# A change to a kernel

A Trainium2 kernel in raw Bass. Each change is traced through the code before it is run; then its result is given, and at the end why.

## The inputs

The reference program's inputs, by name, type and shape:

~~~text
x: float32 [50000, 64]
src: int32 [25000]
dst: int32 [25000]
edge_attr_4: float32 [25000, 4]
edge_type_32: int32 [25000]
node_vec: float32 [50000]
L0_gnn_weight: float32 [32, 64, 64]
L0_gnn_E_per_rel: int32 [32]
L1_gnn_W: float32 [64, 64]
L1_gnn_gamma: float32 [64]
L1_gnn_beta: float32 [64]
L2_gnn_We_k: float32 [64, 1, 64]
L2_gnn_We_b: float32 [1, 64]
L2_gnn_Ws_k: float32 [64, 64]
L2_gnn_Ws_b: float32 [64]
L2_gnn_Wr_k: float32 [64, 1, 64]
L2_gnn_Wr_b: float32 [1, 64]
L2_gnn_Wa_k: float32 [64, 1]
L2_gnn_Wa_b: float32 [1]
L3_gnn_W: float32 [64, 64]
L3_gnn_We: float32 [3, 64]
L3_gnn_be: float32 [64]
L3_gnn_Wpre: float32 [192, 64]
L3_gnn_bpre: float32 [64]
L3_gnn_Wpost: float32 [832, 64]
L3_gnn_bpost: float32 [64]
L3_gnn_Wih: float32 [64, 192]
L3_gnn_bih: float32 [192]
L3_gnn_Whh: float32 [64, 192]
L3_gnn_bhh: float32 [192]
~~~

## The kernel

This version passes the check below. Parts that the changes do not touch are left out, as marked.

~~~python
from contextlib import ExitStack
import concourse.bass as bass
from concourse import mybir
F32 = mybir.dt.float32
BF16 = mybir.dt.bfloat16
I32 = mybir.dt.int32
ALU = mybir.AluOpType
ACT = mybir.ActivationFunctionType
AX = mybir.AxisListType
P = 128
D = 64
EPS = 1e-5
LIMIT = 1e38
FAR = float(1 << 20)
def gnn_kernel(nc, x, src, dst, attr, etype, node_vec, w0, w1, gamma, beta,
               we_k, we_b, ws_k, ws_b, wr_k, wr_b, wa_k, wa_b,
               w3, w3e, b3e, wpre, bpre, wpost, bpost, wih, bih, whh, bhh, out, debug=None):
    N = x.shape[0]
    E = src.shape[0]
    PAIR = 8 * P
    HALF = PAIR // 2
    NPAIR = -(-E // PAIR)
    EP = NPAIR * PAIR
    RQ = EP // 256
    NREL = w0.shape[0]
    assert N % (NPAIR * 80) == 0 and NPAIR % 2 == 1 and NREL == 32 and N % 1000 == 0 and RQ <= P
    UNITS = N // 1000
    HIN = 2 * -(-N // 512)
    HP = HIN // 2
    ROUNDS = (NPAIR - 3) // 2
    with ExitStack() as ctx:
        def sb(name, shape, dt=F32):
            return ctx.enter_context(nc.sbuf_tensor(name, shape, dt))
        def dram(name, shape, dt=F32):
            return nc.dram_tensor(name, shape, dt).ap()
        sems = {}
        def sem(name):
            if name not in sems:
                sems[name] = nc.alloc_semaphore(name=name.replace(" ", "_"))
            return sems[name]
        def stage_over():
            nc.clear_and_free_semaphores(list(sems.values()))
            sems.clear()
# ... lines 44 to 50 stand in the diff
            for i in range(2 * ROUNDS, NPAIR):
# ... lines 52 to 57 stand in the diff
        att_d = dram("att_d", (EP, 4))
        same_prev_d = dram("same_prev_d", (EP,), BF16)
        same_next_d = dram("same_next_d", (EP,), BF16)
        thi_d = dram("thi_d", (EP,), BF16)
        tlo_d = dram("tlo_d", (EP,), BF16)
        lim_d = dram("lim_d", (EP,), BF16)
        rcnt_d = dram("rcnt_d", (EP,))
        amp_d = dram("amp_d", (EP,))
        att_amp_d = dram("att_amp_d", (EP,))
        ew_d = dram("ew_d", (EP,))
        comp_d = dram("comp_d", (4, EP))
        where_d = dram("where_d", (HIN * 256, 1), I32)
        ta = dram("ta", (N + EP, D))
        tb = dram("tb", (N + EP, D))
        def flat(t, p):
            return t.rearrange("(p c) -> p c", p=p)
        def edge_rows(t, i):
            return t[N:N + EP, :].rearrange("(a p c) d -> p a (c d)", p=P, c=8)[:, bass.ds(i, 1), :] \
                .rearrange("p a c -> p (a c)")
        def node_rows(t, i):
            return t[0:N, :].rearrange("(a p c) d -> p a (c d)", a=NPAIR, p=80)[:, bass.ds(i, 1), :] \
                .rearrange("p a c -> p (a c)")
        ident = sb("ident", [P, P])
        ones = sb("ones", [P, P])
        XD = sb("XD", [P, NPAIR * 512])
        HH = sb("HH", [P, NPAIR * 512])
        LI = sb("LI", [P, NPAIR, 3, 8], I32)
        IX = sb("IX", [P, NPAIR * 8], I32)
        LASTF = sb("LASTF", [P, NPAIR * 8])
        RCL = sb("RCL", [P, NPAIR * 8])
# ... lines 88 to 90 left out
        (C_EPS, C_NLIM, C_ATT, C_WEB, C_WAB, C_SGN, C_PRE, C_SPRE, C_POST, C_Z, C_R, C_IN, C_HN,
         C_DZ, C_DR, C_DIN, C_AVG, C_RAVG, C_ONE, C_G0, C_G1, C_G2, C_G3, C_L0, C_L1,
         C_EMPTY, C_TWO, C_C) = range(28)
        def col(n, a=0, b=P):
            return cols[a:b, n:n + 1]
        PS = [ctx.enter_context(nc.psum_tensor(f"ps{n}", [P, 512], F32)) for n in range(8)]
        W0S = sb("W0S", [P, 4, 4, D])
# ... lines 98 to 105 left out
        G = [sb(f"G{k}", [P, 8, D]) for k in range(2)]
        XG = [sb(f"XG{k}", [P, 8, D]) for k in range(2)]
        MG = [sb(f"MG{k}", [P, 8], I32) for k in range(2)]
        ST = [sb(f"ST{k}", [P, 2, 8], I32) for k in range(2)]
# ... lines 110 to 115 left out
        TY = [sb(f"TY{k}", [P, 2, 1024], BF16) for k in range(2)]
# ... lines 117 to 120 left out
        def rows(t):
            return t.rearrange("p (c d) -> p c d", d=D)
# ... lines 123 to 126 left out
        with nc.Block() as block:
            @block.gpsimd
            def _(pool):
# ... lines 130 to 132 left out
                nc.gpsimd.memset(ident[:], 0.0).then_inc(sem("ident zero"), 1)
                nc.gpsimd.memset(ones[:], 1.0)
                pool.wait_ge(sem("ident zero"), 1)
                nc.gpsimd.affine_select(out=ident[:], in_=ident[:], compare_op=ALU.not_equal, fill=1.0,
                                        base=0, pattern=[[-1, P]], channel_multiplier=1)
            @block.sync
            def _(sp):
                s = sem("lists copied")
                sp.dma_start(flat(src_d[0:E], 125), flat(src, 125)).then_inc(s, 16)
                sp.dma_start(flat(dst_d[1:E + 1], 125), flat(dst, 125)).then_inc(s, 16)
# ... lines 143 to 180 left out
        halves = (XD, HH)
# ... lines 182 to 196 left out
        with nc.Block() as block:
# ... lines 198 to 223 left out
            def _(act):
                with act.If(act.value_load(unsorted[0:1, 0:1]) != 0):
                    act.wait_ge(sem("lists loaded"), 64)
                    for h in range(2):
                        for n, t in enumerate((*lists, lists[0])):
                            nc.scalar.activation(mixed[h][:, :, n], t[:, h * P:(h + 1) * P], ACT.Copy).then_inc(sem("interleaved"), 1)
                        nc.scalar.activation(mixed_attrs[h], attrs_of[h], ACT.Copy).then_inc(sem("interleaved"), 1)
                    act.wait_ge(sem("sorted loaded"), 32)
                    for h in range(2):
                        for n, t in enumerate(lists):
                            nc.scalar.activation(t[:, h * P:(h + 1) * P], mixed[h][:, :, n], ACT.Copy).then_inc(sem("separated"), 1)
                        nc.scalar.activation(attrs_of[h], mixed_attrs[h], ACT.Copy).then_inc(sem("separated"), 1)
            @block.vector
            def _(dve):
                with dve.If(dve.value_load(unsorted[0:1, 0:1]) != 0):
# ... lines 239 to 243 left out
                    for h in range(2):
                        with dve.Fori(0, COLS // 2) as c:
                            n = c + h * (COLS // 2)
                            here = halves[h][:, bass.ds(c * P, P)]
                            nc.vector.tensor_tensor(mine, here, ident[:], ALU.mult).then_inc(sem("mine"), 1)
# ... lines 249 to 251 left out
                            nc.vector.scalar_tensor_tensor(out=ties, in0=here, scalar=key, in1=earlier,
                                                           op0=ALU.is_equal, op1=ALU.mult).then_inc(sem("ties"), 1)
# ... lines 254 to 268 left out
            def _(pool):
                with pool.If(pool.value_load(unsorted[0:1, 0:1]) != 0):
# ... lines 271 to 274 left out
                    pool.sem_inc(sem("rank free"), 1)
                    pool.wait_ge(sem("records landed"), 32)
                    for h in range(2):
                        with pool.Fori(0, COLS // 2) as c:
                            n = c + h * (COLS // 2)
                            nc.gpsimd.tensor_copy(record, records[h][:, bass.ds(c, 1), :].rearrange("p a k -> p (a k)")).then_inc(sem("record staged"), 1)
                            pool.wait_ge(sem("record staged"), n + 1)
                            pool.wait_ge(sem("ranked"), n + 1)
                            pool.sem_inc(sem("record turn"), 1)
                            nc.gpsimd.indirect_dma_start(sorted_d, bass.IndirectOffsetOnAxis(ap=rank_i, axis=0), record, None).then_inc(sem("record moved"), 16)
                            pool.wait_ge(sem("record moved"), 16 * n + 16)
                            pool.sem_inc(sem("rank free"), 1)
                    pool.sem_inc(sem("records moved"), 1)
# ... lines 288 to 312 left out
        with nc.Block() as block:
# ... lines 314 to 322 left out
                sp.wait_ge(sem("flags"), 10)
# ... lines 324 to 341 left out
            def _(dve):
                dve.wait_ge(sem("rows loaded"), 96)
                f = sem("flags")
# ... lines 345 to 400 left out
                def turned(n, half):
# ... lines 402 to 431 left out
                pe.wait_ge(sem("flags"), 10)
# ... lines 433 to 498 left out
        HOT_LO = [TY[k][:].rearrange("p a (b l) -> p (a b) l", l=256) for k in range(2)]
# ... lines 500 to 502 left out
        upto, before = words(G[1])[:, 0:P], words(G[1])[0:HP, P:P + HP]
# ... lines 504 to 507 left out
        with nc.Block() as block:
# ... lines 509 to 526 left out
            def _(sp):
# ... lines 528 to 531 left out
                for a in range(2):
                    sp.dma_start(flat(where_d[a * HP * 256:(a + 1) * HP * 256, :].rearrange("n o -> (n o)"), HP),
                                 where_i[:, a * 256:(a + 1) * 256]).then_inc(sem("where written"), 16)
                sp.wait_ge(sem("where written"), 32)
# ... lines 536 to 541 left out
            def _(pe):
                for i in range(NPAIR):
                    pe.wait_ge(sem("hot"), 16 * i + 16)
                    for c in range(8):
                        for a in range(2):
                            ins = nc.tensor.matmul(PS[6 + a][:, 0:HIN], HOT_LO[i % 2][:, c, a * P:(a + 1) * P], hot_hi(i % 2, c),
                                                   start=(i + c == 0), stop=(i == NPAIR - 1 and c == 7))
                    ins.then_inc(sem("counted"), 1)
                pe.wait_ge(sem("orders"), 2)
                pe.wait_ge(sem("histogram"), 2)
                for hf in range(2):
# ... lines 553 to 560 left out
                    nc.tensor.transpose(PS[3][0:HP, o + P:o + 2 * P], high, ident[:]).then_inc(sem("cumulated"), 1)
# ... lines 562 to 569 left out
                nc.tensor.transpose(PS[0][0:D, 192:196], t_e3[:], ident[0:4, 0:4]).then_inc(sem("products"), 1)
# ... lines 571 to 574 left out
                nc.tensor.matmul(PS[1][:, 384:385], t_ws2[:], t_web[:], start=True, stop=True).then_inc(sem("products"), 1)
                pe.wait_ge(sem("factors"), 2)
                nc.tensor.transpose(PS[2][0:D, 0:64], t_w3p[:, 128:192], i64).then_inc(sem("products"), 1)
                pe.wait_ge(sem("factors"), 3)
                nc.tensor.matmul(PS[3][0:D, 0:192], t_ut, t_wih[:], start=True, stop=True).then_inc(sem("products"), 1)
# ... lines 580 to 582 left out
                nc.tensor.matmul(PS[5][:, 0:1], ident[:], t_bias[:, 0:1], start=True, stop=True).then_inc(sem("products"), 1)
# ... lines 584 to 589 left out
            def _(dve):
# ... lines 591 to 599 left out
                for h in range(2):
                    for k in range(4):
                        nc.vector.memset(col(C_G0 + k, h * D, (h + 1) * D), float(2 * k + h)).then_inc(sem("constants"), 1)
                    for m in range(2):
                        nc.vector.memset(col(C_L0 + m, h * D, (h + 1) * D), float(2 * m + h)).then_inc(sem("constants"), 1)
# ... lines 605 to 614 left out
                for i in range(NPAIR):
                    if i >= 2:
                        dve.wait_ge(sem("counted"), i - 1)
                    for c in range(8):
                        n = 8 * i + c
                        nc.vector.tensor_scalar(HOT_LO[i % 2][:, c, :], numbers, lo_f[:, n:n + 1], None, ALU.is_equal).then_inc(sem("hot"), 1)
                        nc.vector.tensor_scalar(hot_hi(i % 2, c), numbers[:, 0:HIN], hi_f[:, n:n + 1], None, ALU.is_equal).then_inc(sem("hot"), 1)
                dve.wait_ge(sem("counted"), NPAIR)
# ... lines 623 to 655 left out
                dve.wait_ge(sem("products"), 1)
# ... lines 657 to 667 left out
                dve.wait_ge(sem("products"), 2)
                nc.vector.tensor_copy(t_w3p, PS[1][0:D, 64:256]).then_inc(f, 1)
                dve.wait_ge(sem("products cleared"), 13)
                for h in range(2):
                    q = slice(h * D, (h + 1) * D)
                    i64 = ident[q, q]
# ... lines 674 to 700 left out
                dve.wait_ge(sem("products"), 3)
                nc.vector.tensor_copy(t_ut, PS[2][0:D, 0:64]).then_inc(f, 1)
                dve.wait_ge(sem("products"), 4)
                nc.vector.tensor_copy(t_gin, PS[3][0:D, 0:192]).then_inc(b, 1)
                dve.wait_ge(sem("products"), 5)
# ... lines 706 to 719 left out
        FL = [sb(f"FL{k}", [P, 512], BF16) for k in range(2)]
        S = sb("S", [P, 512])
        CR = sb("CR", [P, 2])
        MASKED = [[big[2 * h + k // 2][:, (k % 2) * 512:(k % 2 + 1) * 512] for k in range(4)] for h in range(2)]
        CHOSEN = [[big[4 + h][:, m * 512:(m + 1) * 512] for m in range(2)] for h in range(2)]
        def load_flags(sp, t, flags, i, name):
            for h in range(2):
                sp.dma_start(t[h * D:(h + 1) * D, :],
                             flags[bass.ds(i * PAIR + h * HALF, HALF)].rearrange("(o c) -> o c", o=1)
                             .broadcast_to([D, HALF])).then_inc(sem(name), 16)
        def ln_sum(dve, t, k, name, i, bias=False):
            v = t
            if bias:
                nc.vector.tensor_tensor(Y[k][:], t, bcd(CB[:]), ALU.add).then_inc(sem(name + " y"), 1)
                dve.wait_ge(sem(name + " y"), i + 1)
                v = Y[k][:]
            nc.vector.tensor_reduce(SM[k][:, 0, :], v, AX.X, ALU.add).then_inc(sem(name + " sum"), 1)
            dve.wait_ge(sem(name + " sum"), i + 1)
            nc.vector.scalar_tensor_tensor(out=XC[k][:], in0=bc8(SM[k][:, 0, :]), scalar=-1.0 / D, in1=v,
                                           op0=ALU.mult, op1=ALU.add).then_inc(sem(name + " centred"), 1)
        def ln_square(act, k, name, i):
            act.wait_ge(sem(name + " centred"), i + 1)
            nc.scalar.activation(SQ[k][:], XC[k][:], ACT.Square).then_inc(sem(name + " squares"), 1)
        def ln_var(dve, k, name, i):
            dve.wait_ge(sem(name + " squares"), i + 1)
            nc.vector.tensor_reduce(SM[k][:, 1, :], SQ[k][:], AX.X, ALU.add).then_inc(sem(name + " var"), 1)
        def ln_rstd(act, k, name, i):
            act.wait_ge(sem(name + " var"), i + 1)
            nc.scalar.activation(SM[k][:, 2, :], SM[k][:, 1, :], ACT.Ln, scale=1.0 / D, bias=col(C_EPS)).then_inc(sem(name + " log"), 1)
            act.wait_ge(sem(name + " log"), i + 1)
            nc.scalar.activation(SM[k][:, 3, :], SM[k][:, 2, :], ACT.Exp, scale=-0.5).then_inc(sem(name + " rstd"), 1)
        def ln_out(dve, k, name, i, twice=False):
            dve.wait_ge(sem(name + " rstd"), i + 1)
            for c in range(2 if twice else 1):
                nc.vector.scalar_tensor_tensor(out=H[k][:, :, c, :] if twice else H[k][:].rearrange("p a b d -> p (a b d)")[:, 0:512].rearrange("p (c d) -> p c d", d=D),
                                               in0=XC[k][:], scalar=0.0, in1=bc8(SM[k][:, 3, :]),
                                               op0=ALU.max, op1=ALU.mult).then_inc(sem(name + " h"), 1)
        def hrow(k, j):
            return H[k][:].rearrange("p a b d -> p (a b d)")[:, j * P:(j + 1) * P]
        def scan_pair(dve, out, flags, data, carry, name, n):
            for h in range(2):
                q = slice(h * D, (h + 1) * D)
                o = slice((1 - h) * D, (2 - h) * D)
                nc.vector.tensor_tensor_scan(out[q, :], flags[q, :], data[q, :], carry[q, 0:1], ALU.mult, ALU.add).then_inc(sem(name), 1)
                dve.wait_ge(sem(name), n + 2 * h + 1)
                nc.vector.tensor_copy(carry[o, 0:1], out[q, 511:512]).then_inc(sem(name), 1)
                dve.wait_ge(sem(name), n + 2 * h + 2)
        with nc.Block() as block:
# ... lines 768 to 878 stand in the diff
        RU = [big[k][:, 512:1024] for k in range(2)]
        H2 = [big[2 + k][:, 0:512] for k in range(2)]
        def gather_stage(act, i, k, name):
            nc.scalar.activation(ST[k][:, 0, :], IX[:, bass.ds(i * 8, 8)], ACT.Copy).then_inc(sem(name + " staged"), 1)
        def gather(pool, i, k, name, table):
            pool.wait_ge(sem(name + " staged"), i + 1)
            pool.sem_inc(sem(name + " turn"), 1)
            for c in range(8):
                nc.gpsimd.indirect_dma_start(G[k][:, c, :], None, table, bass.IndirectOffsetOnAxis(ap=ST[k][:, 0, c:c + 1], axis=0)).then_inc(sem(f"{name} landed {k}"), 16)
        def turn_rows(pe, k, i, name, out):
            for j in range(4):
                ins = nc.tensor.transpose(out[:, j * P:(j + 1) * P], hrow(k, j), ident[:])
            ins.then_inc(sem(name + " turned"), 1)
        with nc.Block() as block:
            @block.gpsimd
            def _(pool):
                def find(i, k):
                    pool.wait_ge(sem("l1 sources"), i + 1)
                    pool.sem_inc(sem("l1 find turn"), 1)
                    for c in range(8):
                        nc.gpsimd.indirect_dma_start(MG[k][:, c:c + 1], None, where_d, bass.IndirectOffsetOnAxis(ap=ST[k][:, 1, c:c + 1], axis=0)).then_inc(sem(f"l1 found {k}"), 16)
                find(0, 0)
                find(1, 1)
                def body(i, r, k):
                    gather(pool, i, k, "l1", ta)
                    if exists(i + 2):
                        find(i + 2, k)
                rounds(pool, body)
            @block.sync
            def _(sp):
                load_flags(sp, FL[0], same_prev_d, 0, "l1 flags landed 0")
                load_flags(sp, FL[1], same_prev_d, 1, "l1 flags landed 1")
                def body(i, r, k):
                    if exists(i + 2):
                        sp.wait_ge(sem("l1 scanned"), 4 * i + 4)
                        load_flags(sp, FL[k], same_prev_d, i + 2, f"l1 flags landed {k}")
                rounds(sp, body)
            @block.scalar
            def _(act):
                load_log_exp(act)
                def sources(i, k):
                    nc.scalar.activation(ST[k][:, 1, :], LI[:, bass.ds(i, 1), 0, :].rearrange("p a c -> p (a c)"), ACT.Copy).then_inc(sem("l1 sources"), 1)
                def found(i, n, k):
                    act.wait_ge(sem(f"l1 found {k}"), 128 * n + 128)
                    nc.scalar.activation(IX[:, bass.ds(i * 8, 8)], MG[k][:], ACT.Copy).then_inc(sem("l1 found kept"), 1)
                    nc.scalar.activation(ST[k][:, 0, :], MG[k][:], ACT.Copy).then_inc(sem("l1 staged"), 1)
                sources(0, 0)
                sources(1, 1)
                found(0, 0, 0)
                sources(2, 0)
                found(1, 0, 1)
                ln_square(act, 0, "l1", 0)
                ln_rstd(act, 0, "l1", 0)
                def body(i, r, k):
                    if exists(i + 3):
                        sources(i + 3, 1 - k)
                    if exists(i + 2):
                        found(i + 2, r + 1, k)
                    if exists(i + 1):
                        ln_square(act, 1 - k, "l1", i + 1)
                        ln_rstd(act, 1 - k, "l1", i + 1)
                    act.wait_ge(sem("l1 u"), i + 1)
                    nc.scalar.activation(rows(EX[k]), U[k], ACT.Exp).then_inc(sem("l1 exp"), 1)
                    act.wait_ge(sem("l1 elu"), i + 1)
                    nc.scalar.activation(H2[k], HH[:, bass.ds(i * 512, 512)], ACT.Square).then_inc(sem("l1 squared"), 1)
                rounds(act, body)
            @block.tensor
            def _(pe):
                def total(ps, rhs, first, last):
                    return nc.tensor.matmul(ps[:], ones[:], rhs, start=first, stop=last, skip_group_check=True)
                pe.wait_ge(sem("l1 zeros"), 1)
                total(PS[4], H2[0], True, False)
                total(PS[5], H2[0], True, False).then_inc(sem("l1 sums open"), 1)
                def body(i, r, k):
                    pe.wait_ge(sem("l1 h"), i + 1)
                    turn_rows(pe, k, i, "l1", PS[0])
                    pe.wait_ge(sem("l1 scanned"), 4 * i + 4)
                    for j in range(4):
                        ins = nc.tensor.matmul(PS[1][:, j * P:(j + 1) * P], S[:, j * P:(j + 1) * P], bd["w1"][:], start=True, stop=True)
                    ins.then_inc(sem("l1 products"), 1)
                    last = isinstance(i, int) and i == NPAIR - 1
                    pe.wait_ge(sem("l1 elu"), i + 1)
                    total(PS[4], HH[:, bass.ds(i * 512, 512)], False, last)
                    pe.wait_ge(sem("l1 squared"), i + 1)
                    total(PS[5], H2[k], False, last).then_inc(sem("l1 summed"), 1)
                rounds(pe, body)
            @block.vector
            def _(dve):
                nc.vector.memset(CR[:], 0.0).then_inc(sem("l1 carry clear"), 1)
                nc.vector.memset(H2[0], 0.0).then_inc(sem("l1 zeros"), 1)
                dve.wait_ge(sem("l1 landed 0"), 128)
                ln_sum(dve, G[0][:], 0, "l1", 0)
                ln_var(dve, 0, "l1", 0)
                ln_out(dve, 0, "l1", 0)
                dve.wait_ge(sem("l1 sums open"), 1)
                def body(i, r, k):
                    nk, nr = 1 - k, r + k
                    more = exists(i + 1)
                    if more:
                        dve.wait_ge(sem(f"l1 landed {nk}"), 128 * nr + 128)
                        ln_sum(dve, G[nk][:], nk, "l1", i + 1)
                    dve.wait_ge(sem("l1 turned"), i + 1)
                    dve.wait_ge(sem(f"l1 flags landed {k}"), 32 * r + 32)
                    scan_pair(dve, S, FL[k], PS[0], CR, "l1 scanned", 4 * i)
                    if more:
                        ln_var(dve, nk, "l1", i + 1)
                    dve.wait_ge(sem("l1 products"), i + 1)
                    nc.vector.tensor_tensor(U[k], rows(PS[1][:]), bc8(RCL[:, bass.ds(i * 8, 8)]), ALU.mult).then_inc(sem("l1 u"), 1)
                    if more:
                        ln_out(dve, nk, "l1", i + 1)
                    dve.wait_ge(sem("l1 u"), i + 1)
                    nc.vector.tensor_scalar(rows(RU[k]), U[k], 0.0, -1.0, ALU.max, ALU.add).then_inc(sem("l1 relu"), 1)
                    dve.wait_ge(sem("l1 exp"), i + 1)
                    dve.wait_ge(sem("l1 relu"), i + 1)
                    nc.vector.scalar_tensor_tensor(out=HH[:, bass.ds(i * 512, 512)], in0=EX[k], scalar=1.0, in1=RU[k],
                                                   op0=ALU.min, op1=ALU.add).then_inc(sem("l1 elu"), 1)
                rounds(dve, body)
        gb = big[0][:, 0:128]
        bn = big[1][:, 0:64 * 8]
        with nc.Block() as block:
# ... lines 999 to 1010 left out
            def _(pe):
                pe.wait_ge(sem("bn steps"), 9)
                for h in range(2):
                    nc.tensor.matmul(PS[0][h * D:(h + 1) * D, 0:1], CB[0:1, :], ones[0:1, 0:1], start=True, stop=True).then_inc(sem("c turned"), 1)
            @block.vector
            def _(dve):
# ... lines 1017 to 1044 left out
                dve.wait_ge(sem("c turned"), 2)
                nc.vector.tensor_copy(col(C_C), PS[0][:, 0:1])
                dve.wait_ge(q, 9)
        def spread(name, make_z=False):
            stage_over()
            with nc.Block() as block:
                @block.gpsimd
                def _(pool):
                    def body(i, r, k):
                        down = i * -1 + (NPAIR - 1)
                        xd = rows(XD[:, bass.ds(down * 512, 512)])
                        if make_z:
                            nc.gpsimd.tensor_tensor(ZT[:], rows(HH[:, bass.ds(down * 512, 512)]), bcd(AB[:]), ALU.mult).then_inc(sem(name + " ah"), 1)
                            pool.wait_ge(sem(name + " ah"), i + 1)
                            pool.sem_inc(sem(name + " pool turn"), 1)
                            nc.gpsimd.tensor_tensor(xd, xd, ZT[:], ALU.add).then_inc(sem(name + " z"), 1)
                            pool.wait_ge(sem(name + " z"), i + 1)
                        else:
                            pool.wait_ge(sem(name + " y free"), i + 1)
                            pool.sem_inc(sem(name + " pool turn"), 1)
                            nc.gpsimd.tensor_tensor(Y[k][:], xd, bcd(CB[:]), ALU.add).then_inc(sem(name + " y"), 1)
                    if not make_z:
                        pool.sem_inc(sem(name + " y free"), 2)
                    rounds(pool, body)
                @block.sync
                def _(sp):
                    def store(i):
                        down = i * -1 + (NPAIR - 1)
                        sp.wait_ge(sem(name + " z"), i + 1)
                        sp.dma_start(edge_rows(ta, down), XD[:, bass.ds(down * 512, 512)]).then_inc(sem(name + " z written"), 16)
                    load_flags(sp, FL[0], same_next_d, NPAIR - 1, name + " flags landed 0")
                    load_flags(sp, FL[1], same_next_d, NPAIR - 2, name + " flags landed 1")
                    def body(i, r, k):
                        if make_z:
                            store(i)
                        if exists(i + 2):
                            down = i * -1 + (NPAIR - 3)
                            sp.wait_ge(sem(name + " spread"), 4 * i + 4)
                            load_flags(sp, FL[k], same_next_d, down, f"{name} flags landed {k}")
                    rounds(sp, body)
                    if make_z:
                        sp.wait_ge(sem(name + " z written"), 16 * NPAIR)
                @block.scalar
                def _(act):
                    load_log_exp(act)
                    act.sem_inc(sem(name + " kept"), 2)
                    ln_square(act, 0, name, 0)
                    ln_rstd(act, 0, name, 0)
                    def body(i, r, k):
                        down = i * -1 + (NPAIR - 1)
                        if exists(i + 1):
                            ln_square(act, 1 - k, name, i + 1)
                            ln_rstd(act, 1 - k, name, i + 1)
                        act.wait_ge(sem(name + " spread"), 4 * i + 4)
                        nc.scalar.activation(HH[:, bass.ds(down * 512, 512)], big[k][:, 0:512], ACT.Copy).then_inc(sem(name + " kept"), 1)
# ... lines 1100 to 1102 left out
                    def body(i, r, k):
                        pe.wait_ge(sem(name + " h"), i + 1)
                        turn_rows(pe, k, i, name, PS[k])
                    rounds(pe, body)
                @block.vector
                def _(dve):
                    def centre(i, k, at):
                        if make_z:
                            dve.wait_ge(sem(name + " z"), i + 1)
                            ln_sum(dve, rows(XD[:, bass.ds(at, 512)]), k, name, i, bias=True)
                        else:
                            dve.wait_ge(sem(name + " y"), i + 1)
                            ln_sum(dve, Y[k][:], k, name, i)
                            dve.wait_ge(sem(name + " centred"), i + 1)
                            dve.sem_inc(sem(name + " y free"), 1)
# ... lines 1118 to 1127 left out
                    def body(i, r, k):
                        nk = 1 - k
# ... lines 1130 to 1164 left out
        SS = big[7][:].rearrange("p (n c) -> p n c", n=2)
        MSG = XG
        with nc.Block() as block:
# ... lines 1168 to 1171 left out
                def body(i, r, k):
                    if exists(i + 3):
                        gather(pool, i + 3, 1 - k, "l2", ta)
# ... lines 1175 to 1179 left out
                def body(i, r, k):
                    if exists(i + 2):
                        sp.wait_ge(sem("l2 before"), i + 1)
                        load_flags(sp, LIM[k], lim_d, i + 2, f"l2 limits landed {k}")
                    sp.wait_ge(sem("l2 z"), i + 1)
                    sp.dma_start(edge_rows(tb, i), XD[:, bass.ds(i * 512, 512)]).then_inc(sem("l2 rows written"), 16)
# ... lines 1186 to 1232 left out
            def _(pe):
                def products(i, k):
                    pe.wait_ge(sem("l2 h"), i + 1)
                    turn_rows(pe, k, i, "l2", PS[0])
                    hd = HH[:, bass.ds(i * 512, 512)]
                    nc.tensor.matmul(PS[1][:], bd["wr"][:], hd, start=True, stop=False)
                    pe.wait_ge(sem("l2 hs"), i + 1)
                    nc.tensor.matmul(PS[1][:], bd["wews"][:], HS[:], start=False, stop=True)
                    nc.tensor.matmul(PS[2][:], bd["we"][:], HS[:], start=True, stop=True).then_inc(sem("l2 products"), 1)
# ... lines 1242 to 1246 left out
                def body(i, r, k):
                    if exists(i + 1):
                        products(i + 1, 1 - k)
                    pe.wait_ge(sem("l2 summed"), 4 * i + 4)
                    for j in range(4):
                        nc.tensor.transpose(PS[4][:, j * P:(j + 1) * P], SS[:, 0, j * P:(j + 1) * P], ident[:])
                    for j in range(4):
                        ins = nc.tensor.matmul(PS[5][:, 2 * j:2 * j + 2], SS[:, 1, j * P:(j + 1) * P], sel[:], start=True, stop=True)
                    ins.then_inc(sem("l2 back"), 1)
                    if exists(i + 1):
                        logits(i + 1)
                rounds(pe, body)
            @block.vector
            def _(dve):
                def centre(i, n, k):
                    dve.wait_ge(sem(f"l2 landed {k}"), 128 * n + 128)
                    ln_sum(dve, G[k][:], k, "l2", i, bias=True)
# ... lines 1264 to 1334 left out
        FF = TY[0][:, 1, :].bitcast(F32)
        DP = 125
# ... lines 1337 to 1351 left out
        with nc.Block() as block:
# ... lines 1353 to 1361 left out
            def _(sp):
                def load(i, k):
                    sp.dma_start(G[k][0:DP].rearrange("p c d -> p (c d)"), x_u[:, bass.ds(i, 1), :].rearrange("p a c -> p (a c)")).then_inc(sem(f"d landed {k}"), 16)
# ... lines 1365 to 1369 left out
                def body(i, n, j):
                    k = j % 2
                    if unit_exists(i + 4):
                        sp.wait_ge(sem("d y"), i + 3)
                        load(i + 4, k)
                    sp.wait_ge(sem("d o"), i + 1)
                    sp.dma_start(out_u[:, bass.ds(i, 1), :].rearrange("p a c -> p (a c)"), OD[k].rearrange("p c d -> p (c d)")).then_inc(sem(f"d written {k}"), 16)
# ... lines 1377 to 1415 left out
                def body(i, n, j):
                    if unit_exists(i + 3):
                        pool.wait_ge(sem("d o turn"), i + 1)
                        biased(i + 3, n + (j % 2) + 1, (j + 3) % CYCLE)
                    if unit_exists(i + 2):
                        newton(i + 2, j)
# ... lines 1422 to 1437 left out
                def body(i, n, j):
                    k = j % 2
                    act.wait_ge(sem("d n sum"), i + 1)
                    nc.scalar.activation(ND, PS[7][:, 0:DW], ACT.Tanh, bias=col(C_DIN)).then_inc(sem("d n"), 1)
                    if unit_exists(i + 1):
                        ht(i + 1, 1 - k)
                    if unit_exists(i + 2):
                        ln_square(act, k, "d", i + 2)
                    if unit_exists(i + 1):
                        gates(i + 1, 1 - k)
                units(act, body)
            @block.tensor
            def _(pe):
                def start(i, k):
                    pe.wait_ge(sem("d h"), i + 1)
                    for j in range(4):
                        ins = nc.tensor.transpose(PS[1][:, j * DP:(j + 1) * DP], hrow(k, j)[0:DP, :], ident[0:DP, 0:DP])
# ... lines 1455 to 1467 left out
                def body(i, n, j):
# ... lines 1469 to 1472 left out
                    for j in range(4):
                        for t in (ND, FD0):
                            ins = nc.tensor.matmul(PS[0][0:DP, j * P:(j + 1) * P], t[:, j * DP:(j + 1) * DP], ident[:],
# ... lines 1476 to 1481 left out
            def _(dve):
                def centre(i, n, j):
                    k = j % 2
                    dve.wait_ge(sem("d y"), i + 1)
                    nc.vector.tensor_reduce(SM[k][:, 0, :], YD[j], AX.X, ALU.add).then_inc(sem("d sum"), 1)
                    dve.wait_ge(sem("d sum"), i + 1)
                    nc.vector.scalar_tensor_tensor(out=XC[k][:], in0=bc8(SM[k][:, 0, :]), scalar=-1.0 / D, in1=YD[j],
                                                   op0=ALU.mult, op1=ALU.add).then_inc(sem("d centred"), 1)
# ... lines 1490 to 1526 left out
        ZZ = BEFORE
# ... lines 1528 to 1537 left out
        with nc.Block() as block:
# ... lines 1539 to 1654 left out
            def _(pe):
                def dst(i):
# ... lines 1657 to 1666 left out
                def turn(i, k):
                    pe.wait_ge(sem("l3 h"), i + 1)
                    turn_rows(pe, k, i, "l3", PS[0])
# ... lines 1670 to 1681 left out
                def body(i, r, k):
# ... lines 1683 to 1688 left out
                    for h, c in enumerate(both):
                        nc.tensor.matmul(PS[3][:], bd[("mmA", "mmB")[h]][:], MM[:, c], start=False, stop=False)
                        ins = nc.tensor.matmul(PS[3][:], bd[("xxA", "xxB")[h]][:], S2[:, c], start=False, stop=False)
                    ins.then_inc(sem("l3 aggregates used"), 1)
                    for h, c in enumerate(both):
                        pe.wait_ge(sem("l3 scaled"), 2 * i + h + 1)
                        ins = nc.tensor.matmul(PS[3][:], bd[("sumA", "sumB")[h]][:], ZZ[:, c], start=False, stop=(h == 1))
# ... lines 1696 to 1710 left out
                    for j in range(4):
                        ins = nc.tensor.transpose(PS[4][:, j * P:(j + 1) * P], FF[:, j * P:(j + 1) * P], ident[:])
# ... lines 1713 to 1715 left out
            def _(dve):
                def centre(i, n, k):
                    dve.wait_ge(sem(f"l3 landed {k}"), 128 * n + 128)
                    ln_sum(dve, G[k][:], k, "l3", i, bias=True)
# ... lines 1720 to 1818 left out
~~~

## The check

Each version is built for the chip and then run in the instruction-level simulator with its race detector on. The run must end, and the outputs must be finite and agree with the reference within bounds. A version can fail by a data race, a semaphore race, a deadlock, NaN or inf, wrong values, a read of memory that it has not written, or a refusal by the build. The simulator fills memory that was never written with NaN and refuses most reads of bytes that still belong to an earlier tile.

## Change 1, to the kernel above

~~~diff
--- before.py
+++ after.py
@@ -44,7 +44,9 @@
             nc.all_engine_barrier()
         def load_log_exp(act):
             nc.scalar.preload_act_table_set("natural_log_exp_and_others")
-        def rounds(eng, body, first=0):
+        def rounds(eng, body, first=0, peel=0):
+            for i in range(peel):
+                body(i, i // 2, i % 2)
             with eng.Fori(first // 2, ROUNDS) as r:
                 body(2 * r, r, 0)
                 body(2 * r + 1, r, 1)
@@ -52,6 +54,8 @@
                 body(i, i // 2, i % 2)
         def exists(i):
             return not isinstance(i, int) or i < NPAIR
+        def began(i):
+            return not isinstance(i, int) or i >= 0
         src_d = dram("src_d", (EP,), I32)
         dst_d = dram("dst_d", (EP + 2,), I32)
         typ_d = dram("typ_d", (EP,), I32)
@@ -768,111 +772,175 @@
             @block.scalar
             def _(act):
                 load_log_exp(act)
-                def stage(i, k):
-                    nc.scalar.activation(ST[k][:], LI[:, bass.ds(i, 1), 0:2, :].rearrange("p a b c -> p (a b) c"), ACT.Copy).then_inc(sem("l0 staged"), 1)
-                stage(0, 0)
-                stage(1, 1)
-                ln_square(act, 0, "l0", 0)
-                ln_rstd(act, 0, "l0", 0)
-                def body(i, r, k):
-                    if exists(i + 1):
-                        ln_square(act, 1 - k, "l0", i + 1)
-                        ln_rstd(act, 1 - k, "l0", i + 1)
-                    if exists(i + 2):
-                        act.wait_ge(sem("l0 x1"), i + 1)
-                        stage(i + 2, k)
+                def sources(i, k):
+                    nc.scalar.activation(ST[k][:, 0, :], LI[:, bass.ds(i, 1), 0, :].rearrange("p a c -> p (a c)"), ACT.Copy).then_inc(sem("l0 sources"), 1)
+                def targets(i, k):
+                    nc.scalar.activation(ST[k][:, 1, :], LI[:, bass.ds(i, 1), 1, :].rearrange("p a c -> p (a c)"), ACT.Copy).then_inc(sem("l0 targets"), 1)
+                sources(0, 0)
+                sources(1, 1)
+                targets(0, 0)
+                targets(1, 1)
+                act.wait_ge(sem("l0 src landed 0"), 128)
+                sources(2, 0)
+                for i in range(2):
+                    ln_square(act, i, "l0", i)
+                    ln_rstd(act, i, "l0", i)
+                def body(i, r, k):
+                    if exists(i + 3):
+                        act.wait_ge(sem(f"l0 src landed {1 - k}"), 128 * (r + k) + 128)
+                        sources(i + 3, 1 - k)
+                    if exists(i + 2):
+                        ln_square(act, k, "l0", i + 2)
+                        ln_rstd(act, k, "l0", i + 2)
+                        act.wait_ge(sem(f"l0 dst landed {k}"), 128 * r + 128)
+                        targets(i + 2, k)
                 rounds(act, body)
             @block.gpsimd
             def _(pool):
-                def body(i, r, k):
-                    pool.wait_ge(sem("l0 staged"), i + 1)
+                def gather_sources(i, k):
+                    pool.wait_ge(sem("l0 sources"), i + 1)
+                    if not (isinstance(i, int) and i < 2):
+                        pool.wait_ge(sem("l0 centred"), i - 1)
                     pool.sem_inc(sem("l0 turn"), 1)
                     for c in range(8):
                         nc.gpsimd.indirect_dma_start(G[k][:, c, :], None, x, bass.IndirectOffsetOnAxis(ap=ST[k][:, 0, c:c + 1], axis=0)).then_inc(sem(f"l0 src landed {k}"), 16)
+                def gather_targets(i, k):
+                    pool.wait_ge(sem("l0 targets"), i + 1)
+                    if not (isinstance(i, int) and i < 2):
+                        pool.wait_ge(sem("l0 x1"), i - 1)
+                    pool.sem_inc(sem("l0 turn"), 1)
                     for c in range(8):
                         nc.gpsimd.indirect_dma_start(XG[k][:, c, :], None, x, bass.IndirectOffsetOnAxis(ap=ST[k][:, 1, c:c + 1], axis=0)).then_inc(sem(f"l0 dst landed {k}"), 16)
-                rounds(pool, body)
+                for i in range(3):
+                    gather_sources(i, i % 2)
+                def body(i, r, k):
+                    gather_targets(i, k)
+                    if exists(i + 3):
+                        gather_sources(i + 3, 1 - k)
+                rounds(pool, body, first=2, peel=2)
             @block.sync
             def _(sp):
-                def load(i, k):
+                def load_types(i, k):
                     for n, t in enumerate((thi_d, tlo_d)):
                         sp.dma_start(TY[k][:, n, :], t[bass.ds(i * PAIR, PAIR)].rearrange("(o c) -> o c", o=1).broadcast_to([P, PAIR])).then_inc(sem(f"l0 types landed {k}"), 16)
-                    load_flags(sp, FL[k], same_prev_d, i, f"l0 flags landed {k}")
-                load(0, 0)
-                load(1, 1)
+                def store(i):
+                    sp.wait_ge(sem("l0 x1"), i + 1)
+                    sp.dma_start(edge_rows(ta, i), XD[:, bass.ds(i * 512, 512)]).then_inc(sem("l0 rows written"), 16)
+                load_types(0, 0)
+                load_types(1, 1)
+                load_flags(sp, FL[0], same_prev_d, 0, "l0 flags landed 0")
+                load_flags(sp, FL[1], same_prev_d, 1, "l0 flags landed 1")
                 def body(i, r, k):
                     for t in (ta, tb):
                         sp.dma_start(node_rows(t, i), node_rows(x, i)).then_inc(sem("tables filled"), 16)
-                    sp.wait_ge(sem("l0 x1"), i + 1)
-                    sp.dma_start(edge_rows(ta, i), XD[:, bass.ds(i * 512, 512)]).then_inc(sem("l0 rows written"), 16)
-                    if exists(i + 2):
-                        load(i + 2, k)
-                rounds(sp, body)
+                    if began(i - 1):
+                        if exists(i + 1):
+                            sp.wait_ge(sem("l0 scanned"), 4 * i)
+                            load_flags(sp, FL[1 - k], same_prev_d, i + 1, f"l0 flags landed {1 - k}")
+                        store(i - 1)
+                    if exists(i + 2):
+                        sp.wait_ge(sem("l0 chosen"), 4 * i + 4)
+                        load_types(i + 2, k)
+                rounds(sp, body, first=2, peel=2)
+                store(NPAIR - 1)
                 sp.wait_ge(sem("l0 rows written"), 16 * NPAIR)
                 sp.wait_ge(sem("tables filled"), 32 * NPAIR)
             @block.tensor
             def _(pe):
-                def body(i, r, k):
+                def turn(i, k):
                     pe.wait_ge(sem("l0 h"), 2 * i + 2)
                     for h in range(2):
                         for j in range(4):
                             ins = nc.tensor.transpose(PS[h][:, j * P:(j + 1) * P],
                                                       H[k][:, 2 * j + h, :, :].rearrange("p b d -> p (b d)"), ident[:])
                         ins.then_inc(sem("l0 turned"), 1)
-                    for h in range(2):
-                        pe.wait_ge(sem("l0 masked"), 8 * i + 4 * h + 4)
-                        for m in range(2):
-                            for g in range(4):
-                                ins = nc.tensor.matmul(PS[2 + 2 * h + m][:], W0S[:, g, 2 * m:2 * m + 2, :].rearrange("p l o -> p (l o)"),
-                                                       MASKED[h][g], start=(g == 0), stop=(g == 3))
-                        ins.then_inc(sem("l0 products"), 1)
+                def products(i, h):
+                    pe.wait_ge(sem("l0 masked"), 8 * i + 4 * h + 4)
+                    for m in range(2):
+                        for g in range(4):
+                            ins = nc.tensor.matmul(PS[2 + 2 * h + m][:], W0S[:, g, 2 * m:2 * m + 2, :].rearrange("p l o -> p (l o)"),
+                                                   MASKED[h][g], start=(g == 0), stop=(g == 3))
+                    ins.then_inc(sem("l0 products"), 1)
+                def back(i):
+                    pe.wait_ge(sem("l0 scanned"), 4 * i + 4)
+                    for j in range(4):
+                        ins = nc.tensor.transpose(PS[7][:, j * P:(j + 1) * P], S[:, j * P:(j + 1) * P], ident[:])
+                    ins.then_inc(sem("l0 sums back"), 1)
+                turn(0, 0)
+                products(0, 0)
+                def body(i, r, k):
+                    if exists(i + 1):
+                        turn(i + 1, 1 - k)
+                    products(i, 1)
+                    if began(i - 1):
+                        back(i - 1)
+                    if exists(i + 1):
+                        products(i + 1, 0)
                     for h in range(2):
                         pe.wait_ge(sem("l0 chosen"), 4 * i + 2 * h + 2)
                         for m in range(2):
                             ins = nc.tensor.matmul(PS[6][:], bd[("sumA", "sumB")[h]][:], CHOSEN[h][m],
                                                    start=(h + m == 0), stop=(h + m == 2))
                     ins.then_inc(sem("l0 messages"), 1)
-                    pe.wait_ge(sem("l0 scanned"), 4 * i + 4)
-                    for j in range(4):
-                        ins = nc.tensor.transpose(PS[7][:, j * P:(j + 1) * P], S[:, j * P:(j + 1) * P], ident[:])
-                    ins.then_inc(sem("l0 sums back"), 1)
-                rounds(pe, body)
+                rounds(pe, body, first=2, peel=2)
+                back(NPAIR - 1)
             @block.vector
             def _(dve):
+                def centre(i, n, k):
+                    dve.wait_ge(sem(f"l0 src landed {k}"), 128 * n + 128)
+                    ln_sum(dve, G[k][:], k, "l0", i)
+                def masks(i, h, n, k):
+                    if h == 0:
+                        dve.wait_ge(sem(f"l0 types landed {k}"), 32 * n + 32)
+                    dve.wait_ge(sem("l0 turned"), 2 * i + h + 1)
+                    for g in range(4):
+                        nc.vector.scalar_tensor_tensor(out=MASKED[h][g], in0=TY[k][:, 0, h * 512:(h + 1) * 512],
+                                                       scalar=col(C_G0 + g), in1=PS[h][:],
+                                                       op0=ALU.is_equal, op1=ALU.mult).then_inc(sem("l0 masked"), 1)
+                def choose(i, h, k):
+                    dve.wait_ge(sem("l0 products"), 2 * i + h + 1)
+                    for m in range(2):
+                        nc.vector.scalar_tensor_tensor(out=CHOSEN[h][m], in0=TY[k][:, 1, h * 512:(h + 1) * 512],
+                                                       scalar=col(C_L0 + m), in1=PS[2 + 2 * h + m][:],
+                                                       op0=ALU.is_equal, op1=ALU.mult).then_inc(sem("l0 chosen"), 1)
+                def scan(i, n, k):
+                    dve.wait_ge(sem("l0 messages"), i + 1)
+                    dve.wait_ge(sem(f"l0 flags landed {k}"), 32 * n + 32)
+                    scan_pair(dve, S, FL[k], PS[6], CR, "l0 scanned", 4 * i)
+                def add(i, n, k):
+                    dve.wait_ge(sem("l0 sums back"), i + 1)
+                    dve.wait_ge(sem(f"l0 dst landed {k}"), 128 * n + 128)
+                    nc.vector.tensor_tensor(rows(XD[:, bass.ds(i * 512, 512)]), rows(PS[7][:]), XG[k][:], ALU.add).then_inc(sem("l0 x1"), 1)
                 nc.vector.memset(CR[:], 0.0).then_inc(sem("l0 carry clear"), 1)
-                dve.wait_ge(sem("l0 src landed 0"), 128)
-                ln_sum(dve, G[0][:], 0, "l0", 0)
+                centre(0, 0, 0)
                 ln_var(dve, 0, "l0", 0)
                 ln_out(dve, 0, "l0", 0, twice=True)
+                centre(1, 0, 1)
+                masks(0, 0, 0, 0)
+                ln_var(dve, 1, "l0", 1)
+                masks(0, 1, 0, 0)
+                ln_out(dve, 1, "l0", 1, twice=True)
                 def body(i, r, k):
                     nk, nr = 1 - k, r + k
-                    dve.wait_ge(sem(f"l0 types landed {k}"), 32 * r + 32)
-                    for h in range(2):
-                        dve.wait_ge(sem("l0 turned"), 2 * i + h + 1)
-                        for g in range(4):
-                            nc.vector.scalar_tensor_tensor(out=MASKED[h][g], in0=TY[k][:, 0, h * 512:(h + 1) * 512],
-                                                           scalar=col(C_G0 + g), in1=PS[h][:],
-                                                           op0=ALU.is_equal, op1=ALU.mult).then_inc(sem("l0 masked"), 1)
-                    if exists(i + 1):
-                        dve.wait_ge(sem(f"l0 src landed {nk}"), 128 * nr + 128)
-                        ln_sum(dve, G[nk][:], nk, "l0", i + 1)
-                    for h in range(2):
-                        dve.wait_ge(sem("l0 products"), 2 * i + h + 1)
-                        for m in range(2):
-                            nc.vector.scalar_tensor_tensor(out=CHOSEN[h][m], in0=TY[k][:, 1, h * 512:(h + 1) * 512],
-                                                           scalar=col(C_L0 + m), in1=PS[2 + 2 * h + m][:],
-                                                           op0=ALU.is_equal, op1=ALU.mult).then_inc(sem("l0 chosen"), 1)
-                        if h == 0 and exists(i + 1):
-                            ln_var(dve, nk, "l0", i + 1)
-                    if exists(i + 1):
-                        ln_out(dve, nk, "l0", i + 1, twice=True)
-                    dve.wait_ge(sem("l0 messages"), i + 1)
-                    dve.wait_ge(sem(f"l0 flags landed {k}"), 32 * r + 32)
-                    scan_pair(dve, S, FL[k], PS[6], CR, "l0 scanned", 4 * i)
-                    dve.wait_ge(sem("l0 sums back"), i + 1)
-                    dve.wait_ge(sem(f"l0 dst landed {k}"), 128 * r + 128)
-                    nc.vector.tensor_tensor(rows(XD[:, bass.ds(i * 512, 512)]), rows(PS[7][:]), XG[k][:], ALU.add).then_inc(sem("l0 x1"), 1)
-                rounds(dve, body)
+                    choose(i, 0, k)
+                    if began(i - 1):
+                        scan(i - 1, r - 1 + k, nk)
+                    if exists(i + 1):
+                        masks(i + 1, 0, nr, nk)
+                    if exists(i + 2):
+                        centre(i + 2, r + 1, k)
+                    if began(i - 1):
+                        add(i - 1, r - 1 + k, nk)
+                    choose(i, 1, k)
+                    if exists(i + 2):
+                        ln_var(dve, k, "l0", i + 2)
+                    if exists(i + 1):
+                        masks(i + 1, 1, nr, nk)
+                    if exists(i + 2):
+                        ln_out(dve, k, "l0", i + 2, twice=True)
+                rounds(dve, body, first=2, peel=2)
+                scan(NPAIR - 1, (NPAIR - 1) // 2, (NPAIR - 1) % 2)
+                add(NPAIR - 1, (NPAIR - 1) // 2, (NPAIR - 1) % 2)
         stage_over()
         U = [XG[k][:] for k in range(2)]
         EX = [big[k][:, 0:512] for k in range(2)]
~~~

### Trace

1. The diff hunk by hunk.
 - `rounds` gains `peel`: Python trips before a `Fori(first // 2, ROUNDS)`; `began` is added.
 - Scalar: `stage` becomes `sources` and `targets` (the halves of `ST[k]`), with semaphores "l0 sources" and "l0 targets". Layer-norm runs two trips ahead.
 - Gpsimd: gathers into `G` and `XG` are split and run ahead.
 - Sync: `load_types` into `TY`, `load_flags` into `FL`, and `store`, each under a new wait.
 - Tensor: `turn` (PS[0], PS[1]), `products` (PS[2..5]), `back` (PS[7]) and messages (PS[6]) in a skewed order.
 - Vector: `centre`, `masks`, `choose`, `scan` and `add`, skewed, with scan and add of trip i-1 inside trip i.

2. Loop ranges. `ROUNDS = (NPAIR - 3) // 2`, so `2 * ROUNDS` is NPAIR-3. With peel=2 and first=2 the trips are 0, 1, then 2 to NPAIR-4, then three tail trips. The scalar engine uses the unpeeled form and covers the same trips. In the loop i is at most NPAIR-4, so `i + 3` is at most NPAIR-1. `exists` being true for a symbolic i is therefore right, and `began` is true because i is at least 2.

3. Scalar staging. Does `sources(i + 3, 1 - k)` overwrite offsets still in use? The older user of `ST[1-k][:, 0, :]` is trip i+1, whose number in its slot is r+k. The wait is `128 * (r + k) + 128`, which is that gather landed in full. `targets(i + 2, k)` waits for `128 * r + 128` on dst, which is gather i. Before the loop, `sources(2, 0)` waits for 128. Each slot's next gather follows the restaging, so each landing wait has one meaning.

4. Gather destinations. `gather_sources(i)` waits "l0 centred" >= i-1, which is `centre(i-2)` finished, the last reader of `G[k]`. `gather_targets(i)` waits "l0 x1" >= i-1, which is `add(i-2)` finished, the last reader of `XG[k]`. For i=2 both wait for 1. These hold.

5. Layer-norm buffers. `ln_square(i+2)` rewrites `SQ[k]`; the scalar engine has already passed "l0 var" i+1 in `ln_rstd(i)`. `SM[k][:, 3]` of trip i was read by `ln_out(i)`, which precedes `centre(i+2)` on the vector queue, and `ln_rstd(i+2)` follows "l0 var" of i+2. `H[k]` is rewritten by `ln_out(i+2)` in trip i; `turn(i)` was finished when `masks(i, 1)` waited "l0 turned" 2i+2 in trip i-1.

6. PS[0] and PS[1]. `turn(i + 1)` waits "l0 h" 2i+4, from `ln_out(i+1)` in vector trip i-1, which stands after `masks(i, 1)`. In the prologue `ln_out(1)` follows `masks(0, 1)`. The banks are free.

7. MASKED and PS[2..5]. "l0 masked" counts 4, 8, 12, 16 in the order (0,0), (0,1), (1,0), (1,1), matching `8 * i + 4 * h + 4`. `masks(i+1, 0)` rewrites `MASKED[0]` after `choose(i, 0)` waited products 2i+1, so `products(i, 0)` has read it. The other half is covered by 2i+2. `products(i+1, 0)` refills PS[2] and PS[3] only after `masks(i+1, 0)`, which follows `choose(i, 0)` on the vector queue.

8. PS[6]. Messages of trip i begin after "l0 chosen" 4i+2, and `choose(i, 0)` stands before `scan(i - 1)`, which reads PS[6]. Can PE overwrite it early? On PE, `back(i - 1)` precedes messages(i) and holds `pe.wait_ge(sem("l0 scanned"), 4 * i + 4)` with i-1 in place of i, that is 4i, so the scan is over. This closes.

9. CHOSEN. `CHOSEN = [[big[4 + h][:, m * 512:(m + 1) * 512] ...` has one copy per half, no k. Its readers are the message matmuls into PS[6]; their only increment is "l0 messages" on the last one. The writer `choose(i, 0, k)` now stands first in vector trip i, before `scan(i - 1, ...)`, which holds the only wait on "l0 messages".
 What does `choose(i, 0)` wait for? `dve.wait_ge(sem("l0 products"), 2 * i + h + 1)`, that is 2i+1. On PE that increment comes from `products(i + 1, 0)` of the preceding trip, which stands *before* that trip's message matmuls.

10. Run it for i=1. PE trip 0: `turn(1)`, `products(0, 1)` (products = 2), no back, `products(1, 0)` (products = 3), then messages(0): wait chosen 2, two matmuls reading `CHOSEN[0]`, wait chosen 4, two reading `CHOSEN[1]`, messages = 1. Vector trip 0 ends with `ln_out(2)`; trip 1 opens with `choose(1, 0)`, waiting products >= 3, then writing `CHOSEN[0][0]` and `CHOSEN[0][1]`. Products can be 3 while messages(0) is still unread, and nothing makes the vector engine wait for it.

11. Is there an indirect order? Between `choose(0, 1)` and `choose(1, 0)` the vector engine waits on "l0 squares" (scalar), "l0 turned" for `turn(1)` (earlier on PE), and "l0 rstd" (scalar). The scalar side depends on centring, variance and gathers. Sync depends on "l0 chosen", "l0 scanned" and "l0 x1"; none can carry messages(0) here, since `scan(0)` follows `choose(1, 0)`. For a middle trip the latest scan and add passed are those of i-2, so messages(i-1) again has no path. The Trainium skill's overview says the engines run in parallel and order only through semaphores, so the PE read and the vector write of `CHOSEN[0]` are unordered. The removed order had scan's messages wait before the next trip's choose.
 `CHOSEN[1]` is safe: `choose(i, 1)` follows `scan(i-1)`.

12. S, PS[7], CR. `scan(i)` rewrites S after `add(i-1)` waited sums back i. `back(i-1)` refills PS[7] after `scan(i-1)`, which follows `add(i-2)`. CR stays on the vector queue with the waits of `scan_pair`.

13. Sync. `load_flags` for i+1 waits scanned 4i, so `scan(i-1)` has left that slot. `load_types(i+2)` waits chosen 4i+4, after the last reader `choose(i, 1)`. The scan slot number r-1+k equals (i-1)//2. `store(i-1)` waits x1 i. All hold.

14. Deadlock? `add(i-1)` needs `back(i-1)` in PE trip i, behind `turn(i+1)` and `products(i, 1)`, both fed from vector trip i-1. `centre(i+2)` needs `gather_sources(i+2)`, in pool trip i-1, fed by scalar trip i-1 and `centre(i)`. Scalar trip i-1 begins with `sources(i+2)`, after scalar trip i-2, which needs only dst gather i-2. No cycle appears.

15. Weighing. The counts close and the pipeline advances, so no hang precedes. The open fault is the write-after-read on `CHOSEN[0]`, first at trip 1. Slow vector work may often hide it in values, yet a detector working from ordering would report it on any schedule. The forecast is a data race.

Verdict before the run: it fails with a data race (chance of passing: 5 in 100).

### Result

The version failed with a data race.

~~~text
RaceCondition: Single-core race (core 0)
WRITE(big4) without proper synchronization with prior op READ(big4) which is PE instruction #491, but this WRITE is only synchronized with PE instructions through #490.
Prior Instruction I-2544 :  PE Matmult wait:S[l0_chosen]>=2 out=[dt.float32@ps6_set:[[512, 128], [1, 512]]] in=[dt.float32@big4_set:[[1024, 128], [1, 512]], dt.float32@bd_sumA_set:[[128, 128], [1, 128]]] start_tensor_calc=True stop_tensor_calc=False tile_size=(128, 128) tile_position=(0, 0) 
Current Instruction I-2876 : DVE TensorScalarPtr wait:S[l0_products]>=3 out=[dt.float32@big4_set:[[1024, 128], [1, 512]]] in=[dt.bfloat16@TY1_set+1024:[[2048, 128], [1, 512]], dt.float32@cols_set+23:[[32, 128], [1, 1]], dt.float32@ps2_set:[[512, 128], [1, 512]]] op0=AluOpType.is_equal reverse0=False op1=AluOpType.mult reverse1=False apply_transpose=False is_tensor_scalar_addr=False is_scalar_tensor_tensor=True is_tensor_tensor_scan=False negate_second_output=False  update:S[l0_chosen]++1
~~~

## Trying a fix

Steps 9 to 11 found it: the `READ(big4)`, PE #491, waits `l0_chosen>=2`; the DVE write waits `l0_products>=3`, covering PE only through #490. `choose(i, 0)` must also wait for "l0 messages" i; a wait inside `choose` keeps the skew.

~~~diff
--- before.py
+++ after.py
@@ -899,4 +899,6 @@
                                                        op0=ALU.is_equal, op1=ALU.mult).then_inc(sem("l0 masked"), 1)
                 def choose(i, h, k):
+                    if h == 0 and began(i - 1):
+                        dve.wait_ge(sem("l0 messages"), i)
                     dve.wait_ge(sem("l0 products"), 2 * i + h + 1)
                     for m in range(2):
~~~

Count i of "l0 messages" means messages(i-1) have read both halves of `CHOSEN`, so neither rewrite can overtake them. The new risk is deadlock: PE reaches messages(i-1) through `back(i-2)`, `products(i, 0)` and chosen 4i, all fed by vector trip i-1 or earlier, so no cycle forms. `scan(i-1)` already waits for the same count. A second, hidden race remains possible, but the other buffers recount as ordered. Chance of passing: 90 in 100.

The patched version passed the check.

The run confirms that the patch closes the race and that nothing reported was behind it; the patched version was not run on a chip. It cures the fault. It gives up `choose(i, 0)` running beside messages(i-1), including those on `CHOSEN[1]`, since "l0 messages" rises only on the last matmul. The skew stays. Moving that call below `scan(i - 1, ...)`, which waits for the same count, would also do.

## Why change 1 failed

An engine may rewrite a buffer that another engine reads only after a wait, direct or through other engines, on an increment that is ordered after the last read of the old data; "l0 products" at 2i+1 is raised ahead of those readers. Before the change, the wait on "l0 messages" in each vector trip stood ahead of the next trip's choose. The Trainium skill's overview calls unsynced access to one memory a real hazard, so a chip could multiply overwritten messages.

The trace in hindsight. The trace's forecast of a data race was right, and steps 9 to 11 decided it: the buffer without a k, the count of 3 reached before messages(0), and the absence of an indirect path.

Step 14 is false in "which needs only dst gather i-2": scalar trip i-2 also waits for "l0 src landed" of gather i-1, and for "l0 centred" and "l0 var" at i+1 through `ln_square` and `ln_rstd` of trip i. The last two come from vector trip i-2 and gather i-1 from pool trip i-4, so no cycle arises. Step 1 is false in "each under a new wait" for `store`: its wait on "l0 x1" at i+1 already stood before the same DMA in the old body.

The pass of the patched version leaves no reported fault in the remaining steps under the simulator; it settles nothing about a chip. Step 11's claim that `CHOSEN[1]` is safe holds, since `choose(i, 1)` follows `scan(i - 1)`.

To carry over. When a pipelined rewrite moves a consumer's wait into the next trip, check each buffer that another engine reads, those with a single copy first: its next write must be ordered, directly or through other engines, after the last read of the old data. An increment by an earlier matmul on the reader's engine does not give that order; one by the last reader, or by work ordered after it, does.
